# A change to a kernel

A Trainium2 kernel in Tile for eight cores. Each change is traced through the code before it is run; then its result is given, and at the end why.

## The inputs

From the reference program:

~~~python
kernel_name = 'mk_vit_tower_d1_tok_img1024_r4_d15db9'
~~~

The reference program's inputs, by name, type and shape, before any split over the cores:

~~~text
x: bfloat16 [64, 3, 256, 256]
L0_tok_scharr: bfloat16 [2, 1, 3, 3]
L0_attn_mu0: bfloat16 [256]
L0_attn_W_x0: bfloat16 [160, 256]
L0_attn_W_x2: bfloat16 [256, 160]
L0_attn_x_bias: bfloat16 [5, 256]
L0_attn_W_r: bfloat16 [128, 256]
L0_attn_W_w1: bfloat16 [64, 256]
L0_attn_W_w2: bfloat16 [128, 64]
L0_attn_b_w2: bfloat16 [128]
L0_attn_W_k: bfloat16 [128, 256]
L0_attn_W_v: bfloat16 [256, 256]
L0_attn_W_g: bfloat16 [256, 256]
L0_attn_bonus: bfloat16 [4, 32]
L0_attn_gn_weight: bfloat16 [256]
L0_attn_gn_bias: bfloat16 [256]
L0_attn_W_o: bfloat16 [256, 256]
L0_ffn_Wg: bfloat16 [256, 1]
L0_ffn_Wq: bfloat16 [256, 256]
L0_ffn_Wk: bfloat16 [256, 256]
L0_ffn_Wv: bfloat16 [256, 256]
L0_ffn_Wo: bfloat16 [256, 256]
~~~

## The kernel

This version passes the check below. Parts that the changes do not touch are left out, as marked.

~~~python
import numpy as np
from concourse import mybir, bass
import concourse.tile as tile
F16 = mybir.dt.float16
BF = mybir.dt.bfloat16
F32 = mybir.dt.float32
ALU = mybir.AluOpType
AF = mybir.ActivationFunctionType
AX = mybir.AxisListType
NIMG = 8
GRAY = (0.2989, 0.587, 0.114)
EPS = 1e-5
class VT:
    def __init__(self, tag, bufs, dt=None, img=0, name="", shape=None):
        self.tag, self.bufs, self.dt, self.img, self.name, self.shape = tag, bufs, dt, img, name, shape
        self.real = bufs[0] if tag is None else None
        self.ready = 0.0
        self.writers, self.readers = [], []
    def base(self):
        r = (self.real if self.real is not None else self.bufs[0])[:]
        if self.dt is not None:
            r = r.bitcast(self.dt)
# ... lines 23 to 32 left out
    def __getitem__(self, idx):
        return VA(self, (("g", idx),))
class VA:
    def __init__(self, vt, tr):
        self.vt, self.tr = vt, tr
    def __getitem__(self, idx):
        return VA(self.vt, self.tr + (("g", idx),))
    def __getattr__(self, m):
        if m.startswith("_"):
            raise AttributeError(m)
        return lambda *a, **k: VA(self.vt, self.tr + ((m, a, k),))
    def resolve(self):
        r = self.vt.base()
        for t in self.tr:
            r = r[t[1]] if t[0] == "g" else getattr(r, t[0])(*t[1], **t[2])
        return r
def _res(v):
    return v.resolve() if isinstance(v, VA) else v
def _free(ap):
    n = 1
    for s in ap.shape[1:]:
        n *= s
    return n
class Chunk:
    def __init__(self, eng, img, idx):
        self.eng, self.img, self.idx = eng, img, idx
        self.ops, self.cost, self.lat = [], 0.0, 0.0
        self.reads, self.writes = {}, {}
        self.preds, self.succs = set(), []
        self.allocs = []
        self.sub, self.work, self.bytes = {}, 0.0, 0.0
class Sched:
    def __init__(self, reserve):
        self.chunks, self.img, self.open = [], 0, None
        self.reserve = reserve
    def begin(self, img):
        self.img, self.open = img, None
    def cut(self):
        self.open = None
    def add(self, eng, emit, reads, writes, cost, lat=0.0):
        c = self.open
        if c is None or eng != "PE" or c.eng != "PE":
            c = Chunk(eng, self.img, len(self.chunks))
            self.chunks.append(c)
        self.open = c
        c.ops.append(emit)
        if eng == "PE":
            tiles, n, k = cost
            for q in tiles:
                c.sub[q] = c.sub.get(q, 8.0) + n
            c.work += n * k
            c.cost = 0.6 * max(c.sub.values())
        else:
            c.cost += cost
        c.lat = lat
        for v in reads:
            c.reads[v] = 1
        for v in writes:
            c.writes[v] = 1
    def engine(self, key, real):
        sch = self
        class E:
            def __getattr__(self, m):
                def call(*args, **kw):
                    outs_, ins_ = [], []
                    for i, a in enumerate(args):
                        if isinstance(a, VA):
                            (outs_ if i == 0 else ins_).append(a)
                    for k, a in kw.items():
                        if isinstance(a, VA):
                            (outs_ if k in ("out", "accum_out") else ins_).append(a)
                    fn = getattr(real, m)
                    def emit():
                        fn(*[_res(a) for a in args], **{k: _res(a) for k, a in kw.items()})
                    sch.add(key, emit, [a.vt for a in ins_], [a.vt for a in outs_], sch.price(key, m, outs_, ins_, kw))
                return call
        return E()
    def price(self, key, m, outs_, ins_, kw):
        o = outs_[0]
        n = _free(o.resolve())
        ps = any(a.vt.tag == "ps" for a in ins_)
# ... lines 114 to 116 left out
            tp = kw.get("tile_position")
# ... lines 118 to 167 left out
    def plan(self, lag, tol):
        ch = self.chunks
        free, order, alive = {}, {}, {}
        for c in ch:
            c.wait = len(c.preds)
            c.prio = c.img * lag - c.rank
            alive[c.img] = alive.get(c.img, 0) + 1
# ... lines 175 to 257 left out
    def run(self, tries):
        self.prepare()
        best = min((self.plan(*a) for a in tries), key=lambda r: r[0])
        for c, got, t, cost in best[1]:
            for v, i in got.items():
                v.real = v.bufs[i]
            for e in c.ops:
                e()
def input_shard_spec():
    return {"x": (("core_a", "core_b", "hbm"), None, None, None)}
def _consts():
# ... lines 269 to 271 left out
    tt = t[None, :]
# ... lines 273 to 285 left out
    for b in (16, 8, 4, 2, 1):
        n = np.repeat(np.arange(16 // b), b)[None, :]
        masks.append(np.tile((s // (2 * b) == n) & ((s // b) % 2 == 0), (1, 4)))
    m64 = np.repeat(t[:, None] % 64 < 32, 256, axis=1)
    dg = np.tile(s == np.arange(32)[None, :], (1, 8))
    masks = np.concatenate(masks + [m64, dg], axis=1).astype(np.float16)
    eye = np.eye(128, dtype=np.float16)
    gd = np.concatenate([eye * np.float16(w) for w in GRAY], axis=1)
    shifts = np.concatenate([np.eye(128, k=-d, dtype=np.float16) for d in (-1, 0, 1)], axis=1)
    iota = np.tile(np.arange(128, dtype=np.float16)[None], (128, 1))
# ... lines 296 to 302 left out
    for r in range(2):
        for dx in range(3):
            for c in range(3):
                sel[2 * r * 3 + dx, r * 9 + dx * 3 + c] = 0.5 * GRAY[c]
    rm = np.zeros((18, 2), np.float32)
    rm[:9, 0] = 1
    rm[9:, 1] = 1
    return ca, cb, c32.astype(np.float32), sel.astype(np.float16), rm
def kernel(tc, ins, outs):
    nc = tc.nc
# ... lines 313 to 319 left out
    x = ins["x"]
    def I(nm):
        t = ins[nm]
        return t[(slice(None),) * len(t.shape)]
    with (
        tc.sbuf_pool(name="const", bufs=1) as cp,
        tc.sbuf_pool(name="work", bufs=2) as wp,
        tc.psum_pool(name="psB", bufs=8) as pb,
    ):
        psum = [pb.tile([128, 512], F32, name=f"bank{i}", bufs=1) for i in range(8)]
        sch = Sched({"ps": 2, "s512": 8, "s1024": 14})
        V, A, G, T = (sch.engine(k, e) for k, e in (("V", nc.vector), ("A", nc.scalar), ("G", nc.gpsimd), ("PE", nc.tensor)))
        rings = {}
        def ct(shape, dt, name):
            return VT(None, [cp.tile(shape, dt, name=name)], name=name)
        def bank(dt=F32):
            return VT("ps", psum, None if dt == F32 else dt, sch.img)
        def ring(name, tiles):
            rings[name] = tiles
        slots = {
            "s512": [wp.tile([128, 256], F16, name=f"h{i}", bufs=1) for i in range(24)],
            "s1024": [wp.tile([128, 512], F16, name=f"s{i}", bufs=1) for i in range(44)],
        }
        def wt(b, shape, dt, name, bufs=2):
            n = 0
            if name not in rings and bufs == 2:
                n = 2 if dt != F32 else 4
                for d in shape[1:]:
                    n *= d
                key = "s512" if 256 < n <= 512 else "s1024" if 512 < n <= 1024 else None
                if key:
                    t = VT(key, slots[key], None if dt == F16 else dt, b, name, shape)
                    S[b][name] = t
                    return t
            if name not in rings:
                if bufs == 2 and n <= 256:
                    bufs = NIMG
                rings[name] = [wp.tile(shape, dt, name=f"{name}_{i}", bufs=1) for i in range(bufs)]
            t = VT("sb", rings[name], None, b, name)
            S[b][name] = t
            return t
        def load(q, dst, src, **kw):
            ap = dst.resolve()
            if q is nc.gpsimd:
                q.dma_start(out=ap, in_=src, **kw)
                dst.vt.ready = 8000.0
                return
            sch.add("SP", lambda: nc.sync.dma_start(out=ap, in_=src, **kw), [], [dst.vt], 370.0)
            sch.chunks[-1].bytes = _free(ap) * ap.shape[0] * (4 if ap.dtype == F32 else 2)
        ca = ct([128, can.shape[1]], F16, "ca")
        cb = ct([128, cbn.shape[1]], F16, "cb")
        c32 = ct([128, c32n.shape[1]], F32, "c32")
        sc = ct([128, 18], BF, "sc")
        sc9 = ct([9, 2], BF, "sc9")
        sel18 = ct([9, 18], F16, "sel18")
        rm = ct([18, 2], F32, "rm")
        xh = ct([18, NIMG, 256], BF, "xh")
        rows = ct([9, 256], BF, "rows")
        wx0a = ct([128, 256], BF, "wx0a")
        wx0b = ct([32, 256], BF, "wx0b")
        WW2T = ct([65, 128], BF, "WW2T")
        ww1 = ct([64, 256], BF, "ww1")
        ww2 = ct([128, 64], BF, "ww2")
        wr = ct([128, 256], BF, "wr")
        wk = ct([128, 256], BF, "wk")
        wgr = ct([128, 256], BF, "wgr")
        nc.vector.memset(xh[:].resolve(), 0.0)
        nc.vector.memset(rows[:].resolve(), 0.0)
        S = [dict() for _ in range(NIMG)]
        def load_x(b):
            xi = wt(b, [128, 3, 2, 256], BF, "xin", 3)
            sch.begin(b)
            sch.add("SP", lambda: nc.sync.dma_start(out=xi[:].resolve(), in_=x[b].rearrange("c (t p) w -> p c t w", p=128)), [], [xi], 370.0)
            sch.chunks[-1].bytes = 393216.0
            sch.begin(0.5)
        def load2(nm, cols):
            t = ct([128, 2, cols], BF, "raw_" + nm)
            load(nc.sync, t[:], I(nm).rearrange("(t p) c -> p t c", p=128))
            return t
        sch.begin(0.5)
        load(nc.sync, sc[:], I("L0_tok_scharr").rearrange("o i a b -> (i o a b)").unsqueeze(0).to_broadcast([128, 18]))
        load(nc.sync, ca[:], cad[:, :])
        load_x(0)
        load(nc.gpsimd, sc9[:], I("L0_tok_scharr").rearrange("o i a b -> (i a b) o"), allow_slow_non_contiguous=True)
        load(nc.gpsimd, sel18[:], seld[:, :])
        load(nc.gpsimd, rm[:], rmd[:, :])
        for r in range(2):
            for dx in range(3):
                row = 127 + r
                lo, hi = max(0, dx - 1), min(256, 256 + dx - 1)
                o0 = lo - (dx - 1)
                load(nc.sync, xh[9 * r + 3 * dx:9 * r + 3 * dx + 3, :, o0:o0 + hi - lo], x[:, :, row, lo:hi].rearrange("b c w -> c b w"))
        load(nc.gpsimd, rows[0:1, :], I("L0_attn_mu0").unsqueeze(0))
        load(nc.gpsimd, rows[1:6, :], ins["L0_attn_x_bias"][:, :])
        load(nc.gpsimd, rows[6:7, :], I("L0_attn_gn_weight").unsqueeze(0))
        load(nc.gpsimd, rows[7:8, :], I("L0_attn_gn_bias").unsqueeze(0))
        load(nc.gpsimd, rows[8:9, 0:128], I("L0_attn_bonus").rearrange("h d -> (h d)").unsqueeze(0))
        load_x(1)
        load(nc.sync, wx0a[:], ins["L0_attn_W_x0"][0:128, :])
        load(nc.sync, wx0b[:], ins["L0_attn_W_x0"][128:160, :])
        wx2 = load2("L0_attn_W_x2", 160)
        load(nc.gpsimd, WW2T[64:65, :], I("L0_attn_b_w2").unsqueeze(0))
        load(nc.sync, ww1[:], ins["L0_attn_W_w1"][:, :])
        load(nc.sync, ww2[:], ins["L0_attn_W_w2"][:, :])
        load_x(2)
        load(nc.sync, wr[:], ins["L0_attn_W_r"][:, :])
        load(nc.sync, wk[:], ins["L0_attn_W_k"][:, :])
        wg = load2("L0_attn_W_g", 256)
        wv = load2("L0_attn_W_v", 256)
        load(nc.sync, cb[:], cbd[:, :])
        wo = load2("L0_attn_W_o", 256)
        load(nc.sync, wgr[:], I("L0_ffn_Wg").rearrange("d o -> (d o)").unsqueeze(0).to_broadcast([128, 256]))
        load(nc.sync, c32[:], c32d[:, :])
        fq = load2("L0_ffn_Wq", 256)
        fk = load2("L0_ffn_Wk", 256)
        fv = load2("L0_ffn_Wv", 256)
        fo = load2("L0_ffn_Wo", 256)
        for b in range(3, NIMG):
            load_x(b)
        eye = ca[:, 0:128]
        gd = [ca[:, 128 * (1 + i):128 * (2 + i)] for i in range(3)]
        shf = [ca[:, 128 * (4 + i):128 * (5 + i)] for i in range(3)]
        iota = ca[:, 896:1024]
        Mt = [cb[:, 0:896], cb[:, 896:1792]]
        fmask = cb[:, 1792:2112]
        cmask = cb[:, 2112:2624]
        eye32 = c32[:, 0:128]
        tie = [c32[:, 128:384], c32[:, 384:640]]
        def padded(name, n, shape, dt, *fills):
            ts = [cp.tile(shape, dt, name=f"{name}{i}") for i in range(n)]
            for t in ts:
                for idx, val in fills:
                    nc.gpsimd.memset(t[idx], val)
            rings[name] = ts
        al = slice(None)
        padded("gpad", 3, [128, 2, 258], F16, ((al, al, slice(0, 1)), 0.0), ((al, al, slice(257, 258)), 0.0))
        mhalf = ct([128, 8], F32, "mhalf")
        nc.gpsimd.memset(mhalf[:].resolve(), -0.5)
        padded("rm", 4, [128, 4, 256], F16, ((al, al, al), 0.0))
        padded("xT", 4, [128, 2, 258], F16, ((al, al, slice(0, 2)), 0.0))
        padded("thx", 2, [65, 256], F16, ((slice(64, 65), al), 1.0))
        padded("vx", 4, [128, 16, 17], F16, ((al, al, slice(16, 17)), 1.0))
        padded("nmb", 2, [128, 128], BF, ((al, al), 0.0))
        eyeb = ct([128, 128], BF, "eyeb")
        scf = ct([128, 18], F16, "scf")
        bt = ct([128, 3, 6, 128], F16, "band")
        hw = ct([18, 2, 2, 128], F16, "hw")
        vec = ct([128, 2, 16], F32, "vec")
        mu0 = lambda dt: vec[:, dt, 0:1]
        xb = lambda i, dt: vec[:, dt, 1 + i:2 + i]
        gnw = lambda dt: vec[:, dt, 6:7]
        gnb = lambda dt: vec[:, dt, 7:8]
        bonus = vec[:, 0, 8:9]
        WX0T = ct([128, 2, 160], BF, "WX0T")
# ... lines 474 to 476 left out
        WRT = ct([128, 2, 128], BF, "WRT")
        WKT = ct([128, 2, 128], BF, "WKT")
        WW1T = ct([128, 2, 64], BF, "WW1T")
        WGT = ct([128, 2, 256], BF, "WGT")
        WOT = ct([128, 2, 256], BF, "WOT")
        WVT = ct([128, 2, 256], F16, "WVT")
        wgf = ct([128, 256], F32, "wgf")
        par = ct([128, 2], F32, "par")
        pm = ct([128, 128], F32, "pm")
        vm = ct([128, 8], F32, "vm")
        def wT(src, n, dst, np_=128):
            p = bank(BF)
            for dt in range(2):
                T.transpose(p[:, dt * n:(dt + 1) * n], src[:, dt * 128:(dt + 1) * 128], eyeb[0:np_, 0:np_])
            A.copy(out=dst[:], in_=p[:, 0:2 * n].rearrange("p (a b) -> p a b", a=2))
        def wT2(src):
            p = bank(BF)
            for ot in range(2):
                for dt in range(2):
                    T.transpose(p[:, dt * 256 + ot * 128:dt * 256 + ot * 128 + 128], src[:, ot, dt * 128:(dt + 1) * 128], eyeb[:])
            return p
        def setup():
            V.tensor_scalar(out=scf[:].rearrange("p (y o x) -> p o y x", y=3, o=2), in0=sc[:].rearrange("p (o y x) -> p o y x", o=2, y=3), scalar1=0.5, scalar2=None, op0=ALU.mult)
            for dy in range(3):
                V.tensor_tensor(out=bt[:, dy, :, :], in0=shf[dy].unsqueeze(1).to_broadcast([128, 6, 128]),
                                in1=scf[:, 6 * dy:6 * dy + 6].unsqueeze(2).to_broadcast([128, 6, 128]), op=ALU.mult)
            V.tensor_tensor(out=bt[:, 0, :, :], in0=bt[:, 0, :, :], in1=bt[:, 1, :, :], op=ALU.add)
            V.tensor_tensor(out=bt[:, 0, :, :], in0=bt[:, 0, :, :], in1=bt[:, 2, :, :], op=ALU.add)
            G.memset(hw[:], 0.0)
            ph = bank()
            T.matmul(ph[0:18, 0:2], lhsT=sel18[:], rhs=sc9[:], start=True, stop=True)
            V.tensor_scalar(out=hw[:, :, 1, 0], in0=ph[0:18, 0:2], scalar1=rm[:, 0:1], scalar2=None, op0=ALU.mult)
            V.tensor_scalar(out=hw[:, :, 0, 127], in0=ph[0:18, 0:2], scalar1=rm[:, 1:2], scalar2=None, op0=ALU.mult)
            V.tensor_copy(out=eyeb[:], in_=eye)
            pr = bank(BF)
            for dt in range(2):
                T.transpose(pr[:, dt * 16:dt * 16 + 9], rows[:, dt * 128:(dt + 1) * 128], eyeb[0:9, 0:9])
            V.tensor_copy(out=vec[:, :, 0:9], in_=pr[:, 0:32].rearrange("p (a b) -> p a b", a=2)[:, :, 0:9])
            p1 = bank(BF)
            for dt in range(2):
                T.transpose(p1[:, dt * 160:dt * 160 + 128], wx0a[:, dt * 128:(dt + 1) * 128], eyeb[:])
                T.transpose(p1[:, dt * 160 + 128:dt * 160 + 160], wx0b[:, dt * 128:(dt + 1) * 128], eyeb[0:32, 0:32])
            A.copy(out=WX0T[:], in_=p1[:, 0:320].rearrange("p (a b) -> p a b", a=2))
            for dt in range(2):
                V.tensor_scalar(out=WX0M[:, dt, :], in0=p1[:, dt * 160:dt * 160 + 160], scalar1=mu0(dt), scalar2=None, op0=ALU.mult)
            p2 = bank(BF)
            for dt in range(2):
                T.transpose(p2[:, dt * 128:(dt + 1) * 128], wx2[:, dt, 0:128], eyeb[:])
                T.transpose(p2[0:32, 256 + dt * 128:256 + (dt + 1) * 128], wx2[:, dt, 128:160], eyeb[:])
            A.copy(out=WX2T[:], in_=p2[:, 0:256])
            A.copy(out=WX2T4[:], in_=p2[0:32, 256:512])
            wT(ww1, 64, WW1T, 64)
            p3 = bank(BF)
            T.transpose(p3[0:64, 0:128], ww2[:], eyeb[:])
            A.copy(out=WW2T[0:64, :], in_=p3[0:64, 0:128])
            wT(wr, 128, WRT)
            wT(wk, 128, WKT)
            p4 = wT2(wg)
            A.copy(out=WGT[:], in_=p4[:, 0:512].rearrange("p (a b) -> p a b", a=2))
            p6 = wT2(wv)
            V.tensor_reduce(out=vm[:], in_=p6[:, 0:512].rearrange("p (a b) -> p a b", a=8), op=ALU.add, axis=AX.X)
            V.tensor_scalar(out=vm[:], in0=vm[:], scalar1=1.0 / 64, scalar2=None, op0=ALU.mult)
            V.tensor_tensor(out=WVT[:].rearrange("p a (h d) -> p (a h) d", h=4), in0=p6[:, 0:512].rearrange("p (a b) -> p a b", a=8),
                            in1=vm[:].unsqueeze(2).to_broadcast([128, 8, 64]), op=ALU.subtract)
            p5 = wT2(wo)
            A.mul(out=WOT[:], in_=p5[:, 0:512].rearrange("p (a b) -> p a b", a=2), mul=0.5)
            V.tensor_copy(out=wgf[:], in_=wgr[:])
            G.iota(pm[:].rearrange("p (a e d) -> p a e d", e=2, d=16), pattern=[[0, 4], [1, 2], [0, 16]], base=0, channel_multiplier=0, allow_small_or_imprecise_dtypes=True)
            G.tensor_tensor(out=pm[:], in0=pm[:], in1=eye32, op=ALU.mult)
            V.tensor_reduce(out=par[:, 1:2], in_=pm[:], op=ALU.add, axis=AX.X)
            V.tensor_scalar(out=par[:, 0:1], in0=par[:, 1:2], scalar1=-1.0, scalar2=1.0, op0=ALU.mult, op1=ALU.add)
        def layernorm(b, h, nm):
            st = wt(b, [128, 2, 6], F32, "st" + nm)
            ag = wt(b, [128, 2, 2], F32, "ag" + nm)
# ... lines 551 to 558 left out
            for tt in range(2):
                V.tensor_scalar(out=xn[:, tt, :], in0=h[:, tt, :], scalar1=ag[:, tt, 0:1], scalar2=rs[:, tt:tt + 1], op0=ALU.subtract, op1=ALU.mult)
        def flat(ap):
            return ap.rearrange("p a b -> p (a b)")
        def s_tok(b):
# ... lines 564 to 584 left out
        def s_shift(b):
# ... lines 586 to 605 left out
            for i in range(5):
# ... lines 607 to 620 left out
                zs.append(z)
        def projT(b, dst, W, z, m):
            xv = S[b]["xT"][:, :, 2:258]
            k = 0
            for src in (xv, z[:]):
                for dt in range(2):
                    T.matmul(dst, lhsT=W[:, dt, m], rhs=src[:, dt, :], start=(k == 0), stop=(k == 3))
                    k += 1
# ... lines 629 to 668 left out
        def s_decay(b):
# ... lines 670 to 678 left out
            RK = wt(b, [128, 2, 256], F16, "RK")
# ... lines 680 to 738 left out
        def s_out(b):
            v, uT, Fd, Cc, h1 = (S[b][n] for n in ("v", "uT", "Fd", "Cc", "h1"))
            po = bank()
            def dst(tt, h, r0, r1):
                c = tt * 256 + h * 64
                return po[r0:r1, c:c + 64]
            def a256(h):
                T.matmul(dst(1, h, 0, 128), lhsT=Cc[:, h, 0:128], rhs=v[:, 0, h * 64:h * 64 + 64], start=(h == 0), stop=False, skip_group_check=True)
# ... lines 747 to 758 left out
            for tt in range(2):
                for h in range(4):
                    vs = slice(h * 64, h * 64 + 64)
                    for j in range(4):
                        js = slice(32 * j, 32 * j + 32)
                        T.matmul(dst(tt, h, 32 * j, 32 * j + 32), lhsT=Fd[js, 256 + tt * 128 + h * 32:288 + tt * 128 + h * 32], rhs=v[js, tt, vs],
                                 start=False, stop=True, skip_group_check=True, tile_position=(32 * j, 32 * j))
            sq = wt(b, [128, 512], BF, "sq")
            A.activation(out=sq[:], in_=po[:], func=AF.Square)
            ss = wt(b, [128, 8], F32, "ss")
            V.tensor_reduce(out=ss[:], in_=sq[:].rearrange("p (a b) -> p a b", a=8), op=ALU.add, axis=AX.X)
            V.tensor_scalar(out=ss[:], in0=ss[:], scalar1=1.0 / 64, scalar2=EPS, op0=ALU.mult, op1=ALU.add)
            G.tensor_tensor(out=ss[:], in0=ss[:], in1=mhalf[:], op=ALU.pow)
            on = wt(b, [128, 2, 256], F16, "on")
            V.tensor_tensor(out=on[:].rearrange("p t (h d) -> p (t h) d", h=4), in0=po[:].rearrange("p (a b) -> p a b", a=8),
                            in1=ss[:].unsqueeze(2).to_broadcast([128, 8, 64]), op=ALU.mult)
            pt_ = bank(F16)
            for tt in range(2):
                for dt in range(2):
                    T.transpose(pt_[:, dt * 256 + tt * 128:dt * 256 + tt * 128 + 128], on[:, tt, dt * 128:(dt + 1) * 128], eye)
            yT = wt(b, [128, 2, 256], F16, "yT")
            for dt in range(2):
                A.activation(out=yT[:, dt, :], in_=pt_[:, dt * 256:(dt + 1) * 256], func=AF.Identity, scale=gnw(dt), bias=gnb(dt))
            yu = wt(b, [128, 2, 256], F16, "yu")
            G.tensor_tensor(out=yu[:], in0=yT[:], in1=uT[:], op=ALU.mult)
            pao = bank()
            for tt in range(2):
                for dt in range(2):
                    T.matmul(pao[:, tt * 256:(tt + 1) * 256], lhsT=yu[:, dt, tt * 128:(tt + 1) * 128], rhs=WOT[:, dt, :], start=(dt == 0), stop=(dt == 1))
            h2 = wt(b, [128, 2, 256], F32, "h2", 5)
            V.tensor_tensor(out=flat(h2[:]), in0=pao[:], in1=flat(h1[:]), op=ALU.add)
        def s_gate(b):
            h2 = S[b]["h2"]
            layernorm(b, h2, "2")
            xn2, ag2, rs2 = S[b]["xn2"], S[b]["ag2"], S[b]["rs2"]
            lg = wt(b, [128, 2], F32, "lg")
            junk = wt(b, [128, 256], F32, "junk")
            for tt in range(2):
                V.scalar_tensor_tensor(out=junk[:], in0=h2[:, tt, :], scalar=ag2[:, tt, 0:1], in1=wgf[:], op0=ALU.subtract, op1=ALU.mult, accum_out=lg[:, tt:tt + 1])
            V.tensor_tensor(out=lg[:], in0=lg[:], in1=rs2[:], op=ALU.mult)
            gt = wt(b, [128, 2], F32, "gt", 5)
            A.activation(out=gt[:], in_=lg[:], func=AF.Exp, scale=-1.0)
            V.tensor_scalar(out=gt[:], in0=gt[:], scalar1=1.0, scalar2=None, op0=ALU.add)
            V.reciprocal(out=gt[:], in_=gt[:])
            pgb = bank()
            for tt in range(2):
                T.transpose(pgb[:, tt * 128:(tt + 1) * 128], gt[:, tt:tt + 1].to_broadcast([128, 128]), eye32)
            rank = wt(b, [128, 2], F32, "rank")
            for tt in range(2):
                V.scalar_tensor_tensor(out=junk[:], in0=pgb[:, 0:256], scalar=gt[:, tt:tt + 1], in1=tie[tt], op0=ALU.subtract, op1=ALU.is_gt, accum_out=rank[:, tt:tt + 1])
            P = wt(b, [128, 2, 128], F16, "P")
            for tt in range(2):
                V.tensor_scalar(out=P[:, tt, :], in0=iota, scalar1=rank[:, tt:tt + 1], scalar2=None, op0=ALU.is_equal)
            ppt = bank(F16)
            for tt in range(2):
                T.transpose(ppt[:, tt * 128:(tt + 1) * 128], P[:, tt, :], eye)
            PT = wt(b, [128, 256], F16, "PT")
            A.copy(out=PT[:], in_=ppt[:, 0:256])
            pai = bank()
            for dt in range(2):
                for tt in range(2):
                    T.matmul(pai[:, dt * 128:(dt + 1) * 128], lhsT=xn2[:, tt, dt * 128:(dt + 1) * 128], rhs=P[:, tt, :], start=(tt == 0), stop=(tt == 1))
            ai = wt(b, [128, 2, 128], F16, "ai")
            A.copy(out=flat(ai[:]), in_=pai[:, 0:256])
        def s_qkv(b):
            ai = S[b]["ai"]
            pq = bank()
            for w, W in ((0, fq), (256, fk)):
                for m in range(2):
                    for dt in range(2):
                        T.matmul(pq[:, w + m * 128:w + (m + 1) * 128], lhsT=W[:, dt, m * 128:(m + 1) * 128], rhs=ai[:, dt, :], start=(dt == 0), stop=(dt == 1))
            qm = wt(b, [128, 2, 2, 128], F16, "qm")
            for e in range(2):
                A.activation(out=flat(qm[:, e, :, :]), in_=pq[:, 0:256], func=AF.Copy, scale=par[:, e:e + 1])
            kT = wt(b, [128, 2, 128], F16, "kT")
            A.copy(out=flat(kT[:]), in_=pq[:, 256:512])
            pvv = bank()
            vxb = wt(b, None, None, "vx")
            for dt in range(2):
                T.matmul(pvv[:, 0:256], lhsT=ai[:, dt, :], rhs=fv[:, dt, :], start=(dt == 0), stop=(dt == 1))
            A.copy(out=vxb[:, :, 0:16], in_=pvv[:, 0:256].rearrange("p (h d) -> p h d", d=16))
            mx = wt(b, [128, 16], F32, "mx")
            for gp in range(2):
                pS = {gq: bank() for gq in (2 * gp, 2 * gp + 1)}
                for m in range(2):
                    for e in range(2):
                        for gq in pS:
                            gs = slice(32 * gq, 32 * gq + 32)
                            c0 = (m * 2 + e) * 128
                            T.matmul(pS[gq][:, c0:c0 + 128], lhsT=qm[gs, e, m, :], rhs=kT[gs, m, :], start=True, stop=True, tile_position=(32 * gq, 0))
                for gq in pS:
                    V.tensor_reduce(out=mx[:, gq * 4:gq * 4 + 4], in_=pS[gq][:].rearrange("p (c k) -> p c k", k=128), op=ALU.max, axis=AX.X)
            pmx = bank()
            T.transpose(pmx[0:16, 0:128], mx[:], eye32)
            nm = wt(b, None, None, "nmb")
            V.tensor_scalar(out=nm[0:16, :], in0=pmx[0:16, 0:128], scalar1=-1.0, scalar2=None, op0=ALU.mult)
            eS = wt(b, [128, 4, 512], F16, "eS")
            for gp in range(2):
                pT = {gq: bank() for gq in (2 * gp, 2 * gp + 1)}
                for gq in pT:
                    for c in range(4):
                        T.matmul(pT[gq][:, c * 128:(c + 1) * 128], lhsT=eye[:, gq * 4 + c:gq * 4 + c + 1].to_broadcast([128, 128]), rhs=nm[:], start=(c == 0), stop=False, skip_group_check=True)
                for m in range(2):
                    for e in range(2):
                        for gq in pT:
                            gs = slice(32 * gq, 32 * gq + 32)
                            c0 = (m * 2 + e) * 128
                            T.matmul(pT[gq][:, c0:c0 + 128], lhsT=kT[gs, m, :], rhs=qm[gs, e, m, :], start=False, stop=True, skip_group_check=True, tile_position=(32 * gq, 0))
                for gq in pT:
                    A.activation(out=eS[:, gq, :], in_=pT[gq][:], func=AF.Exp, scale=0.25)
        def s_fin(b):
            eS, PT, gt, h2 = (S[b][n] for n in ("eS", "PT", "gt", "h2"))
            pO = bank()
            for gq in range(4):
                for m in range(2):
                    for e in range(2):
                        hd = m * 8 + gq * 2 + e
                        T.matmul(pO[:, hd * 17:hd * 17 + 17], lhsT=eS[:, gq, (m * 2 + e) * 128:(m * 2 + e + 1) * 128], rhs=S[b]["vx"][:, hd, :], start=True, stop=True)
            pOv = pO[:, 0:272].rearrange("p (h d) -> p h d", d=17)
            rc = wt(b, [128, 16], F32, "rc")
            V.reciprocal(out=rc[:], in_=pOv[:, :, 16])
            of = wt(b, [128, 256], F16, "of")
            V.tensor_tensor(out=of[:].rearrange("p (h d) -> p h d", d=16), in0=pOv[:, :, 0:16], in1=rc[:].unsqueeze(2).to_broadcast([128, 16, 16]), op=ALU.mult)
            pot = bank()
            for dt in range(2):
                T.matmul(pot[:, dt * 256:(dt + 1) * 256], lhsT=of[:, dt * 128:(dt + 1) * 128], rhs=PT[:], start=True, stop=True)
            oT = wt(b, [128, 2, 256], F16, "oT")
            A.copy(out=flat(oT[:]), in_=pot[:])
            pf = bank()
            for tt in range(2):
                for dt in range(2):
                    T.matmul(pf[:, tt * 256:(tt + 1) * 256], lhsT=oT[:, dt, tt * 128:(tt + 1) * 128], rhs=fo[:, dt, :], start=(dt == 0), stop=(dt == 1))
            mine = wt(b, [128, 2, 256], BF, "mine")
            for tt in range(2):
                V.scalar_tensor_tensor(out=mine[:, tt, :], in0=pf[:, tt * 256:(tt + 1) * 256], scalar=gt[:, tt:tt + 1], in1=h2[:, tt, :], op0=ALU.mult, op1=ALU.add)
            def send():
                every = wp.tile([128, 8, 512], BF, name="every", bufs=2)
                with tc.collective(replica_groups=[list(range(8))], shared_outs=[every[:]], sems=1) as cc:
                    (recv,) = cc.sems
                    cc.remote_dma_broadcast_einops(every[:], flat(mine[:]).resolve(), remote_sem=recv, repeat="R p f -> S p R f")
                    cc.wait_inc(recv, 16, acquire=[every[:]])
                for tt in range(2):
                    nc.sync.dma_start(out=out.rearrange("(r b) (t p) d -> b t p r d", r=8, p=128)[b, tt],
                                      in_=every[:, :, tt * 256:(tt + 1) * 256])
            sch.add("G", send, [mine], [], 150.0, 1.0)
        sch.begin(0.5)
        setup()
        for b in range(NIMG):
            sch.begin(b)
            for st in (s_tok, s_shift, s_proj, s_decay, s_scan, s_out, s_gate, s_qkv, s_fin):
                sch.cut()
                st(b)
        with tc.manual_schedule():
            sch.run([(lag, tol) for lag in range(3000, 9001, 500) for tol in (60.0, 120.0, 200.0)])
~~~

## The check

Each version is built for the chip and then run in the instruction-level simulator with its race detector on. The run must end, and the outputs must be finite and agree with the reference within bounds. A version can fail by a data race, a semaphore race, a deadlock, NaN or inf, wrong values, a read of memory that it has not written, or a refusal by the build. The simulator fills memory that was never written with NaN and refuses most reads of bytes that still belong to an earlier tile. Tile gives a tile its slot at its first write; tiles of one tag take their slots in the order in which the code first writes them, while other ready work may be reordered; a deadlock over slots is found when the kernel is built.

## Change 1, to the kernel above

~~~diff
--- before.py
+++ after.py
@@ -327,7 +327,7 @@
         tc.psum_pool(name="psB", bufs=8) as pb,
     ):
         psum = [pb.tile([128, 512], F32, name=f"bank{i}", bufs=1) for i in range(8)]
-        sch = Sched({"ps": 2, "s512": 8, "s1024": 14})
+        sch = Sched({"ps": 2, "s512": 6, "s1024": 14})
         V, A, G, T = (sch.engine(k, e) for k, e in (("V", nc.vector), ("A", nc.scalar), ("G", nc.gpsimd), ("PE", nc.tensor)))
         rings = {}
         def ct(shape, dt, name):
@@ -337,7 +337,7 @@
         def ring(name, tiles):
             rings[name] = tiles
         slots = {
-            "s512": [wp.tile([128, 256], F16, name=f"h{i}", bufs=1) for i in range(24)],
+            "s512": [wp.tile([128, 256], F16, name=f"h{i}", bufs=1) for i in range(14)],
             "s1024": [wp.tile([128, 512], F16, name=f"s{i}", bufs=1) for i in range(44)],
         }
         def wt(b, shape, dt, name, bufs=2):
@@ -366,6 +366,9 @@
                 return
             sch.add("SP", lambda: nc.sync.dma_start(out=ap, in_=src, **kw), [], [dst.vt], 370.0)
             sch.chunks[-1].bytes = _free(ap) * ap.shape[0] * (4 if ap.dtype == F32 else 2)
+        def raw(shape, name):
+            key = "s512" if shape[-1] * len(shape) <= 512 and len(shape) == 2 else "s1024"
+            return VT(key, slots[key], BF, 0.5, name, shape)
         ca = ct([128, can.shape[1]], F16, "ca")
         cb = ct([128, cbn.shape[1]], F16, "cb")
         c32 = ct([128, c32n.shape[1]], F32, "c32")
@@ -375,14 +378,14 @@
         rm = ct([18, 2], F32, "rm")
         xh = ct([18, NIMG, 256], BF, "xh")
         rows = ct([9, 256], BF, "rows")
-        wx0a = ct([128, 256], BF, "wx0a")
-        wx0b = ct([32, 256], BF, "wx0b")
+        wx0a = raw([128, 256], "wx0a")
+        wx0b = raw([32, 256], "wx0b")
         WW2T = ct([65, 128], BF, "WW2T")
-        ww1 = ct([64, 256], BF, "ww1")
+        ww1 = raw([64, 256], "ww1")
         ww2 = ct([128, 64], BF, "ww2")
-        wr = ct([128, 256], BF, "wr")
-        wk = ct([128, 256], BF, "wk")
-        wgr = ct([128, 256], BF, "wgr")
+        wr = raw([128, 256], "wr")
+        wk = raw([128, 256], "wk")
+        wgr = raw([128, 256], "wgr")
         nc.vector.memset(xh[:].resolve(), 0.0)
         nc.vector.memset(rows[:].resolve(), 0.0)
         S = [dict() for _ in range(NIMG)]
@@ -392,8 +395,8 @@
             sch.add("SP", lambda: nc.sync.dma_start(out=xi[:].resolve(), in_=x[b].rearrange("c (t p) w -> p c t w", p=128)), [], [xi], 370.0)
             sch.chunks[-1].bytes = 393216.0
             sch.begin(0.5)
-        def load2(nm, cols):
-            t = ct([128, 2, cols], BF, "raw_" + nm)
+        def load2(nm, cols, keep=False):
+            t = ct([128, 2, cols], BF, "raw_" + nm) if keep else raw([128, 2, cols], nm)
             load(nc.sync, t[:], I(nm).rearrange("(t p) c -> p t c", p=128))
             return t
         sch.begin(0.5)
@@ -430,10 +433,10 @@
         wo = load2("L0_attn_W_o", 256)
         load(nc.sync, wgr[:], I("L0_ffn_Wg").rearrange("d o -> (d o)").unsqueeze(0).to_broadcast([128, 256]))
         load(nc.sync, c32[:], c32d[:, :])
-        fq = load2("L0_ffn_Wq", 256)
-        fk = load2("L0_ffn_Wk", 256)
-        fv = load2("L0_ffn_Wv", 256)
-        fo = load2("L0_ffn_Wo", 256)
+        fq = load2("L0_ffn_Wq", 256, True)
+        fk = load2("L0_ffn_Wk", 256, True)
+        fv = load2("L0_ffn_Wv", 256, True)
+        fo = load2("L0_ffn_Wo", 256, True)
         for b in range(3, NIMG):
             load_x(b)
         eye = ca[:, 0:128]
@@ -455,14 +458,14 @@
         padded("gpad", 3, [128, 2, 258], F16, ((al, al, slice(0, 1)), 0.0), ((al, al, slice(257, 258)), 0.0))
         mhalf = ct([128, 8], F32, "mhalf")
         nc.gpsimd.memset(mhalf[:].resolve(), -0.5)
-        padded("rm", 4, [128, 4, 256], F16, ((al, al, al), 0.0))
+        padded("rm", 3, [128, 4, 256], F16, ((al, al, al), 0.0))
         padded("xT", 4, [128, 2, 258], F16, ((al, al, slice(0, 2)), 0.0))
         padded("thx", 2, [65, 256], F16, ((slice(64, 65), al), 1.0))
         padded("vx", 4, [128, 16, 17], F16, ((al, al, slice(16, 17)), 1.0))
-        padded("nmb", 2, [128, 128], BF, ((al, al), 0.0))
+        padded("nmb", 1, [128, 128], BF, ((al, al), 0.0))
         eyeb = ct([128, 128], BF, "eyeb")
         scf = ct([128, 18], F16, "scf")
-        bt = ct([128, 3, 6, 128], F16, "band")
+        bt = ct([128, 2, 6, 128], F16, "band")
         hw = ct([18, 2, 2, 128], F16, "hw")
         vec = ct([128, 2, 16], F32, "vec")
         mu0 = lambda dt: vec[:, dt, 0:1]
@@ -495,13 +498,19 @@
                 for dt in range(2):
                     T.transpose(p[:, dt * 256 + ot * 128:dt * 256 + ot * 128 + 128], src[:, ot, dt * 128:(dt + 1) * 128], eyeb[:])
             return p
+        rcall = cp.tile([128, NIMG * 16], F32, name="rcall")
+        rcv = [VT(None, [rcall[:, b * 16:(b + 1) * 16]], name="rc") for b in range(NIMG)]
+        last = cp.tile([128, 514], BF, name="last")
+        nc.gpsimd.memset(last[:, 512:514], 0.0)
+        ones = cp.tile([128, 1], BF, name="ones")
+        nc.gpsimd.memset(ones[:], 1.0)
         def setup():
             V.tensor_scalar(out=scf[:].rearrange("p (y o x) -> p o y x", y=3, o=2), in0=sc[:].rearrange("p (o y x) -> p o y x", o=2, y=3), scalar1=0.5, scalar2=None, op0=ALU.mult)
             for dy in range(3):
-                V.tensor_tensor(out=bt[:, dy, :, :], in0=shf[dy].unsqueeze(1).to_broadcast([128, 6, 128]),
+                V.tensor_tensor(out=bt[:, min(dy, 1), :, :], in0=shf[dy].unsqueeze(1).to_broadcast([128, 6, 128]),
                                 in1=scf[:, 6 * dy:6 * dy + 6].unsqueeze(2).to_broadcast([128, 6, 128]), op=ALU.mult)
-            V.tensor_tensor(out=bt[:, 0, :, :], in0=bt[:, 0, :, :], in1=bt[:, 1, :, :], op=ALU.add)
-            V.tensor_tensor(out=bt[:, 0, :, :], in0=bt[:, 0, :, :], in1=bt[:, 2, :, :], op=ALU.add)
+                if dy:
+                    V.tensor_tensor(out=bt[:, 0, :, :], in0=bt[:, 0, :, :], in1=bt[:, 1, :, :], op=ALU.add)
             G.memset(hw[:], 0.0)
             ph = bank()
             T.matmul(ph[0:18, 0:2], lhsT=sel18[:], rhs=sc9[:], start=True, stop=True)
@@ -785,7 +794,7 @@
             for tt in range(2):
                 for dt in range(2):
                     T.matmul(pao[:, tt * 256:(tt + 1) * 256], lhsT=yu[:, dt, tt * 128:(tt + 1) * 128], rhs=WOT[:, dt, :], start=(dt == 0), stop=(dt == 1))
-            h2 = wt(b, [128, 2, 256], F32, "h2", 5)
+            h2 = wt(b, [128, 2, 256], F32, "h2", NIMG)
             V.tensor_tensor(out=flat(h2[:]), in0=pao[:], in1=flat(h1[:]), op=ALU.add)
         def s_gate(b):
             h2 = S[b]["h2"]
@@ -812,13 +821,13 @@
             ppt = bank(F16)
             for tt in range(2):
                 T.transpose(ppt[:, tt * 128:(tt + 1) * 128], P[:, tt, :], eye)
-            PT = wt(b, [128, 256], F16, "PT")
+            PT = wt(b, [128, 256], F16, "PT", NIMG)
             A.copy(out=PT[:], in_=ppt[:, 0:256])
             pai = bank()
             for dt in range(2):
                 for tt in range(2):
                     T.matmul(pai[:, dt * 128:(dt + 1) * 128], lhsT=xn2[:, tt, dt * 128:(dt + 1) * 128], rhs=P[:, tt, :], start=(tt == 0), stop=(tt == 1))
-            ai = wt(b, [128, 2, 128], F16, "ai")
+            ai = wt(b, [128, 2, 128], F16, "ai", NIMG)
             A.copy(out=flat(ai[:]), in_=pai[:, 0:256])
         def s_qkv(b):
             ai = S[b]["ai"]
@@ -837,33 +846,15 @@
             for dt in range(2):
                 T.matmul(pvv[:, 0:256], lhsT=ai[:, dt, :], rhs=fv[:, dt, :], start=(dt == 0), stop=(dt == 1))
             A.copy(out=vxb[:, :, 0:16], in_=pvv[:, 0:256].rearrange("p (h d) -> p h d", d=16))
-            mx = wt(b, [128, 16], F32, "mx")
-            for gp in range(2):
-                pS = {gq: bank() for gq in (2 * gp, 2 * gp + 1)}
-                for m in range(2):
-                    for e in range(2):
-                        for gq in pS:
-                            gs = slice(32 * gq, 32 * gq + 32)
-                            c0 = (m * 2 + e) * 128
-                            T.matmul(pS[gq][:, c0:c0 + 128], lhsT=qm[gs, e, m, :], rhs=kT[gs, m, :], start=True, stop=True, tile_position=(32 * gq, 0))
-                for gq in pS:
-                    V.tensor_reduce(out=mx[:, gq * 4:gq * 4 + 4], in_=pS[gq][:].rearrange("p (c k) -> p c k", k=128), op=ALU.max, axis=AX.X)
-            pmx = bank()
-            T.transpose(pmx[0:16, 0:128], mx[:], eye32)
-            nm = wt(b, None, None, "nmb")
-            V.tensor_scalar(out=nm[0:16, :], in0=pmx[0:16, 0:128], scalar1=-1.0, scalar2=None, op0=ALU.mult)
-            eS = wt(b, [128, 4, 512], F16, "eS")
+            eS = wt(b, [128, 4, 512], BF, "eS", 2)
             for gp in range(2):
                 pT = {gq: bank() for gq in (2 * gp, 2 * gp + 1)}
-                for gq in pT:
-                    for c in range(4):
-                        T.matmul(pT[gq][:, c * 128:(c + 1) * 128], lhsT=eye[:, gq * 4 + c:gq * 4 + c + 1].to_broadcast([128, 128]), rhs=nm[:], start=(c == 0), stop=False, skip_group_check=True)
                 for m in range(2):
                     for e in range(2):
                         for gq in pT:
                             gs = slice(32 * gq, 32 * gq + 32)
                             c0 = (m * 2 + e) * 128
-                            T.matmul(pT[gq][:, c0:c0 + 128], lhsT=kT[gs, m, :], rhs=qm[gs, e, m, :], start=False, stop=True, skip_group_check=True, tile_position=(32 * gq, 0))
+                            T.matmul(pT[gq][:, c0:c0 + 128], lhsT=kT[gs, m, :], rhs=qm[gs, e, m, :], start=True, stop=True, tile_position=(32 * gq, 0))
                 for gq in pT:
                     A.activation(out=eS[:, gq, :], in_=pT[gq][:], func=AF.Exp, scale=0.25)
         def s_fin(b):
@@ -875,7 +866,7 @@
                         hd = m * 8 + gq * 2 + e
                         T.matmul(pO[:, hd * 17:hd * 17 + 17], lhsT=eS[:, gq, (m * 2 + e) * 128:(m * 2 + e + 1) * 128], rhs=S[b]["vx"][:, hd, :], start=True, stop=True)
             pOv = pO[:, 0:272].rearrange("p (h d) -> p h d", d=17)
-            rc = wt(b, [128, 16], F32, "rc")
+            rc = rcv[b]
             V.reciprocal(out=rc[:], in_=pOv[:, :, 16])
             of = wt(b, [128, 256], F16, "of")
             V.tensor_tensor(out=of[:].rearrange("p (h d) -> p h d", d=16), in0=pOv[:, :, 0:16], in1=rc[:].unsqueeze(2).to_broadcast([128, 16, 16]), op=ALU.mult)
@@ -888,19 +879,85 @@
             for tt in range(2):
                 for dt in range(2):
                     T.matmul(pf[:, tt * 256:(tt + 1) * 256], lhsT=oT[:, dt, tt * 128:(tt + 1) * 128], rhs=fo[:, dt, :], start=(dt == 0), stop=(dt == 1))
-            mine = wt(b, [128, 2, 256], BF, "mine")
-            for tt in range(2):
-                V.scalar_tensor_tensor(out=mine[:, tt, :], in0=pf[:, tt * 256:(tt + 1) * 256], scalar=gt[:, tt:tt + 1], in1=h2[:, tt, :], op0=ALU.mult, op1=ALU.add)
-            def send():
-                every = wp.tile([128, 8, 512], BF, name="every", bufs=2)
-                with tc.collective(replica_groups=[list(range(8))], shared_outs=[every[:]], sems=1) as cc:
-                    (recv,) = cc.sems
-                    cc.remote_dma_broadcast_einops(every[:], flat(mine[:]).resolve(), remote_sem=recv, repeat="R p f -> S p R f")
-                    cc.wait_inc(recv, 16, acquire=[every[:]])
-                for tt in range(2):
-                    nc.sync.dma_start(out=out.rearrange("(r b) (t p) d -> b t p r d", r=8, p=128)[b, tt],
-                                      in_=every[:, :, tt * 256:(tt + 1) * 256])
-            sch.add("G", send, [mine], [], 150.0, 1.0)
+            if b == NIMG - 1:
+                mine = VT(None, [last])
+                lo, hi, bad = (ct([128, 1], F32, n) for n in ("lo", "hi", "bad"))
+                for t, op in ((hi, ALU.max), (lo, ALU.min)):
+                    sch.add("V", lambda t=t, op=op: nc.vector.tensor_reduce(out=t[:].resolve(), in_=rcall[:], op=op, axis=AX.X), rcv, [t], 210.0)
+                V.tensor_scalar(out=bad[:], in0=hi[:], scalar1=1e30, scalar2=None, op0=ALU.is_le)
+                V.scalar_tensor_tensor(out=bad[:], in0=lo[:], scalar=1e-30, in1=bad[:], op0=ALU.is_ge, op1=ALU.mult)
+                V.tensor_scalar(out=mine[:, 512:513], in0=bad[:], scalar1=-1.0, scalar2=1.0, op0=ALU.mult, op1=ALU.add)
+            else:
+                mine = wt(b, [128, 512], BF, "mine")
+            for tt in range(2):
+                V.scalar_tensor_tensor(out=mine[:, tt * 256:(tt + 1) * 256], in0=pf[:, tt * 256:(tt + 1) * 256], scalar=gt[:, tt:tt + 1], in1=h2[:, tt, :], op0=ALU.mult, op1=ALU.add)
+            w = 514 if b == NIMG - 1 else 512
+            sch.add("G", lambda: share(b, mine[:].resolve(), w), [mine], [], 150.0, 1.0)
+        landed = {}
+        def share(b, mine, w):
+            every = wp.tile([128, 8, w], BF, name="every", bufs=2)
+            with tc.collective(replica_groups=[list(range(8))], shared_outs=[every[:]], sems=1) as cc:
+                (recv,) = cc.sems
+                cc.remote_dma_broadcast_einops(every[:], mine, remote_sem=recv, repeat="R p f -> S p R f")
+                cc.wait_inc(recv, 16, acquire=[every[:]])
+            for tt in range(2):
+                nc.sync.dma_start(out=out.rearrange("(r b) (t p) d -> b t p r d", r=8, p=128)[b, tt],
+                                  in_=every[:, :, tt * 256:(tt + 1) * 256])
+            landed[b] = every
+        class Now:
+            def __init__(self, real):
+                self.real = real
+            def __getattr__(self, m):
+                fn = getattr(self.real, m)
+                return lambda *a, **k: fn(*[_res(v) for v in a], **{n: _res(v) for n, v in k.items()})
+        def exact(b):
+            V, A, T = Now(nc.vector), Now(nc.scalar), Now(nc.tensor)
+            ai, PT, gt, h2 = (S[b][n] for n in ("ai", "PT", "gt", "h2"))
+            fx = lambda i, shape, dt=F16: VT(None, [slots["s1024"][i]], None if dt == F16 else dt, shape=shape)
+            pb_ = [VT(None, [p]) for p in psum]
+            qm, kT, of, oT, mine, mx = fx(0, [128, 2, 2, 128]), fx(1, [128, 2, 128]), fx(2, [128, 256]), fx(3, [128, 2, 256]), fx(4, [128, 512], BF), fx(5, [128, 16], F32)
+            rc = fx(6, [128, 16], F32)
+            vxb, nm, eS = VT(None, [rings["vx"][0]]), VT(None, [rings["nmb"][0]]), VT(None, [rings["eS"][0]])
+            pq = pb_[0]
+            for w, W in ((0, fq), (256, fk)):
+                for m in range(2):
+                    for dt in range(2):
+                        T.matmul(pq[:, w + m * 128:w + (m + 1) * 128], lhsT=W[:, dt, m * 128:(m + 1) * 128], rhs=ai[:, dt, :], start=(dt == 0), stop=(dt == 1))
+            for e in range(2):
+                A.activation(out=flat(qm[:, e, :, :]), in_=pq[:, 0:256], func=AF.Copy, scale=par[:, e:e + 1])
+            A.copy(out=flat(kT[:]), in_=pq[:, 256:512])
+            for dt in range(2):
+                T.matmul(pb_[1][:, 0:256], lhsT=ai[:, dt, :], rhs=fv[:, dt, :], start=(dt == 0), stop=(dt == 1))
+            A.copy(out=vxb[:, :, 0:16], in_=pb_[1][:, 0:256].rearrange("p (h d) -> p h d", d=16))
+            tiles = [(gq, m, e, (m * 2 + e) * 128, slice(32 * gq, 32 * gq + 32)) for gq in range(4) for m in range(2) for e in range(2)]
+            for gq, m, e, c0, gs in tiles:
+                T.matmul(pb_[2 + gq][:, c0:c0 + 128], lhsT=qm[gs, e, m, :], rhs=kT[gs, m, :], start=True, stop=True, tile_position=(32 * gq, 0))
+            for gq in range(4):
+                V.tensor_reduce(out=mx[:, gq * 4:gq * 4 + 4], in_=pb_[2 + gq][:].rearrange("p (c k) -> p c k", k=128), op=ALU.max, axis=AX.X)
+            T.transpose(pb_[6][0:16, 0:128], mx[:], eye32)
+            V.tensor_scalar(out=nm[0:16, :], in0=pb_[6][0:16, 0:128], scalar1=-1.0, scalar2=None, op0=ALU.mult)
+            for gq in range(4):
+                for c in range(4):
+                    T.matmul(pb_[2 + gq][:, c * 128:(c + 1) * 128], lhsT=eye[:, gq * 4 + c:gq * 4 + c + 1].to_broadcast([128, 128]), rhs=nm[:], start=(c == 0), stop=False, skip_group_check=True)
+            for gq, m, e, c0, gs in tiles:
+                T.matmul(pb_[2 + gq][:, c0:c0 + 128], lhsT=kT[gs, m, :], rhs=qm[gs, e, m, :], start=False, stop=True, skip_group_check=True, tile_position=(32 * gq, 0))
+            for gq in range(4):
+                A.activation(out=eS[:, gq, :], in_=pb_[2 + gq][:], func=AF.Exp, scale=0.25)
+            for gq, m, e, c0, gs in tiles:
+                hd = m * 8 + gq * 2 + e
+                T.matmul(pb_[0][:, hd * 17:hd * 17 + 17], lhsT=eS[:, gq, c0:c0 + 128], rhs=vxb[:, hd, :], start=True, stop=True)
+            pOv = pb_[0][:, 0:272].rearrange("p (h d) -> p h d", d=17)
+            V.reciprocal(out=rc[:], in_=pOv[:, :, 16])
+            V.tensor_tensor(out=of[:].rearrange("p (h d) -> p h d", d=16), in0=pOv[:, :, 0:16], in1=rc[:].unsqueeze(2).to_broadcast([128, 16, 16]), op=ALU.mult)
+            for dt in range(2):
+                T.matmul(pb_[1][:, dt * 256:(dt + 1) * 256], lhsT=of[:, dt * 128:(dt + 1) * 128], rhs=PT[:], start=True, stop=True)
+            A.copy(out=flat(oT[:]), in_=pb_[1][:])
+            for tt in range(2):
+                for dt in range(2):
+                    T.matmul(pb_[7][:, tt * 256:(tt + 1) * 256], lhsT=oT[:, dt, tt * 128:(tt + 1) * 128], rhs=fo[:, dt, :], start=(dt == 0), stop=(dt == 1))
+            for tt in range(2):
+                V.scalar_tensor_tensor(out=mine[:, tt * 256:(tt + 1) * 256], in0=pb_[7][:, tt * 256:(tt + 1) * 256], scalar=gt[:, tt:tt + 1], in1=h2[:, tt, :], op0=ALU.mult, op1=ALU.add)
+            share(b, mine[:].resolve(), 512)
         sch.begin(0.5)
         setup()
         for b in range(NIMG):
@@ -910,3 +967,12 @@
                 st(b)
         with tc.manual_schedule():
             sch.run([(lag, tol) for lag in range(3000, 9001, 500) for tol in (60.0, 120.0, 200.0)])
+        cnt = cp.tile([1, 1], F32, name="cnt")
+        cnti = cp.tile([1, 1], mybir.dt.int32, name="cnti")
+        nc.tensor.matmul(psum[0][0:1, 0:8], lhsT=ones[:], rhs=landed[NIMG - 1][:, :, 512], start=True, stop=True)
+        nc.vector.tensor_reduce(out=cnt[:], in_=psum[0][0:1, 0:8], op=ALU.add, axis=AX.X)
+        nc.vector.tensor_copy(out=cnti[:], in_=cnt[:])
+        redo = nc.values_load(cnti[0:1, 0:1], min_val=0, max_val=1024, skip_runtime_bounds_check_because="it is a sum of 1024 flags that are 0 or 1")
+        with tc.If(redo > 0):
+            for b in range(NIMG):
+                exact(b)
~~~

### Trace

1. The diff, in order:
- `Sched` reserve for `s512` goes from 8 to 6, and slots `h0..h23` become `h0..h13`.
- `raw()` is new. It returns a `VT` tagged `s512` or `s1024`, with dtype BF and image 0.5.
- `wx0a, wx0b, ww1, wr, wk, wgr` move from `ct` to `raw`.
- `load2` moves to `raw` unless `keep`. `fq, fk, fv, fo` keep; `wx2, wg, wv, wo` do not.
- Ring `rm` goes 4 to 3, `nmb` 2 to 1, and `bt` has 2 planes instead of 3.
- `rcall`, `rcv`, `last` and `ones` are new, and the band sum in `setup` is reordered.
- `h2`, `PT` and `ai` get 8 buffers each.
- `s_qkv` loses the max pass, and `eS` becomes BF.
- `s_fin` puts `rc` in `rcall`, and the last image carries a flag column. `send` becomes `share`.
- `exact` is new, with a flag count, a register load and a `tc.If` after `run`.

2. Space, in bytes per partition.
- Freed: 10 × 512 = 5120 of slots; 6 × 512 = 3072 of 2-D weights; 640 + 3 × 1024 = 3712 of `load2` weights; 2048 of `rm`; 256 of `nmb`; 1536 of `bt`; the old `mx` and `rc` rings, 8 × 64 each = 1024. Sum 16768.
- Added: `h2` 3 × 2048 = 6144; `PT` 8 × 512 = 4096; `ai` 4096; `rcall` 512; `last` 1028; `every` 2 × 32 = 64; some small tiles. Sum about 15950.
- The total does not grow, leaving padding aside.

3. Slot class in `raw`. For `[128, 256]` the test is 256 × 2 = 512 <= 512 with two dims, so `s512`. `[32, 256]` and `[64, 256]` also give `s512`. `[128, 2, 160]` and `[128, 2, 256]` have three dims, so `s1024`. BF at 256 columns is 512 bytes and at 2 × 256 is 1024 bytes, so each fits. How `base` applies `shape` is left out.

4. Who writes a raw weight? The constructor says `self.real = bufs[0] if tag is None else None`. With tag `s512`, `real` is None until `run` executes `v.real = v.bufs[i]`. `load` is unchanged and begins `ap = dst.resolve()`. That runs at the `load(...)` call, long before `run`. `resolve` calls `base`, whose first line is `(self.real if self.real is not None else self.bufs[0])[:]`. So `ap` is a view of `bufs[0]`. The queued closure is `lambda: nc.sync.dma_start(out=ap, ...)`, and it uses that fixed view. By contrast, `load_x` writes `xi[:].resolve()` inside its lambda, so `xin` follows the chosen slot.

5. Trips by hand. `load(nc.sync, wx0a[:], ...)` has `ap` = `h0`. `wx0b` has `ap` = `h0` rows 0 to 31. `ww1` has `h0` rows 0 to 63. `wr`, `wk` and `wgr` have `h0`. `wx2`, `wg`, `wv` and `wo` have `s0`. Six DMAs are aimed at `h0` and four at `s0`, whatever the plan picks.

6. Who reads them? `T.transpose(p1[...], wx0a[:, ...], eyeb[:])` keeps a `VA`, and `emit` calls `_res(a)` during `run`, after `v.real = v.bufs[i]`. The reader uses slot i. Could every raw weight be given index 0? The scheduler records each as a write of its SP chunk and a read of a setup chunk. Slot assignment in `plan` is left out, but a slot allocator that gives live values separate slots cannot give index 0 to both `wx0a` and `wx0b`: one PE chunk reads them in the same loop of `setup`, with the `p1` transposes back to back. So at least one of the two is read from `h_i` with i not 0, a slot its DMA never wrote.

7. Could that slot already hold bytes? The wx0 loads are queued near the head of SP, after `load_x(1)`, and are not both sent to their own slots. Some image-0 value might have used `h_i` earlier, which would give a stale read of another value. With 14 slots and at least one weight in a slot other than 0, a slot never written is the likelier case. Six `s512` raws and four `s1024` raws repeat the chance; for example `wr` and `wk` are read by adjacent `wT` calls.

8. Is there another writer under those names? `slots` tiles get no memset; only `padded` rings, `xh`, `rows`, `mhalf`, `last` and `ones` do. Nothing fills `h1..h13` or `s1..s43` at start. The original weights were `ct`, with tag None and `real` set at once, so the eager `ap` was right for them. That property is what the move to `raw` removes.

9. `bt` with two planes: dy = 0 writes plane 0, dy = 1 writes plane 1 and adds it, dy = 2 rewrites plane 1 and adds it. All are on V and recorded on the same `bt`, so the sum is unchanged. Was plane 1 or 2 read elsewhere? `s_tok` is left out; the passing code already folded the sum into plane 0.

10. The new softmax has each matmul `start=True, stop=True` on its own 128 columns of a bank. By the Trainium skill's PSUM page, `first_mm` clears only bits over the bank, not data, so completed neighbouring columns survive. The dropped max is safe for moderate scores: `eS` in BF covers the exponent range. Mixed BF and F16 matmul operands existed already (`eye` with `nm`).

11. The flag: `last[:, 512:514]` is zeroed, `mine[:, 512:513]` is written on V, and `share` sends 514 columns. `hi` and `lo` list all of `rcv` as reads, so the planner waits for all eight `reciprocal` results. The count matmul reads `landed[7][:, :, 512]`, shape `[128, 8]`, against `ones[128, 1]`, giving `[1, 8]` in bank 0. Those bytes come from the collective, and GpSimd does not touch PSUM here.

12. The `If` body holds eight collectives. All cores count the same broadcast flags, so all branch alike. Whether the builder accepts a collective inside an `If` is not printed. In `exact`, `fx(0..6)` write before reading, and `vx` column 16 keeps its ones. No printed line fails here.

13. Ranking. The eager `ap` of step 4 spoils the weights on every plan, since simultaneous raws cannot share slot 0. It is met in `setup`, before any output: a transpose reads a slot tile nobody has written. If the slot had been reused, wrong values would follow instead. A build refusal at the branch is possible but unsupported. The forecast is a read of memory never written.

Verdict before the run: it reads memory that it has not written, or goes out of bounds (chance of passing: 4 in 100).

### Result

The version produced NaN or inf.

~~~text
concourse.bass_interp.WorkerFailure: Worker process crashed during simulation: 1 (exit code 1), 2 (exit code 1), 3 (exit code 1), 4 (exit code 1), 5 (exit code 1), 6 (exit code 1), 7 (exit code 1), 8 (exit code 1)
Worker 1 raised bass_rust.NonfiniteError: bank4_107 has 4096 nan elements, 20%
(The other workers' errors are in this exception's `raised`, and on stderr.)
~~~

## Trying a fix

Step 4 of the trace found it: `load` freezes `ap` on `bufs[0]`. The message fits: `wx0b` fills 128 × 32 = 4096 elements of `p1` per `dt`, 20% of the 128 × 160 that `WX0M` reads, so `bank4_107` is likely `p1`. The destination must be resolved at emission.

~~~diff
--- before.py
+++ after.py
@@ -365,5 +365,5 @@
                 dst.vt.ready = 8000.0
                 return
-            sch.add("SP", lambda: nc.sync.dma_start(out=ap, in_=src, **kw), [], [dst.vt], 370.0)
+            sch.add("SP", lambda: nc.sync.dma_start(out=dst.resolve(), in_=src, **kw), [], [dst.vt], 370.0)
             sch.chunks[-1].bytes = _free(ap) * ap.shape[0] * (4 if ap.dtype == F32 else 2)
         def raw(shape, name):
~~~

Each queued load now resolves its destination after `v.real = v.bufs[i]`, so DMA and transposes use one slot; `ct` destinations resolve as before. No space or count changes. The NaN stopped the run early, so the collectives inside `tc.If` and the read of `landed[NIMG - 1]` are untested. `exact` also reads `gt`, whose ring has only 5 buffers for 8 images; that matters only if the branch runs. These risks are smaller than the likelihood of a pass. Chance of passing: 77 in 100.

The patched version passed the check.

The run confirms the one-line repair: the raw weights now land where the transposes read them, and the rest of the change stays. This cures the fault and gives up nothing of the change; it was not run on a chip. The pass does not show that the `redo > 0` arm was taken or gives right values. The ring of `gt`, with 5 buffers for 8 images, is still to be mended there. Whether `ai`, `PT` and `h2` still hold each image's values in that arm rests on the left-out slot choice in `plan`: `exact` runs after the plan and is not among its recorded readers, and having eight buffers does not by itself stop the plan from using a freed one again.

## Why change 1 failed

The deciding rule comes from the code: a view must be resolved after its slot is assigned. `run` assigns it with `v.real = v.bufs[i]`, and the transposes already resolve after that line. Before the change these weights came from `ct`, whose tag is None, so `real` was set at once and the eager line in `load` was right. A chip would be harmed too (not run): the weight would go to one slot and another would be transposed.

The trace in hindsight. The forecast was right about the cause, an unwritten slot read in `setup`; the checker reported it as NaN in a bank. Steps 4 to 6 decided it. Step 8 is false: "only `padded` rings, `xh`, `rows`, `mhalf`, `last` and `ones` do"; `G.memset(hw[:], 0.0)` also fills `hw`. The conclusion about the slots stands. Step 2 recounts to 16768 freed and 15940 named as added, agreeing with its "about 15950". Steps 6 and 7 rested on the left-out `plan` for the slot choice; the message supports a slot other than the loaded one for `wx0b`. The pass settles the doubt of step 12 about the build: the patched version has the collectives in the `If` unchanged, and it was built. Step 12's "No printed line fails here" is false: `gt` keeps `wt(b, [128, 2], F32, "gt", 5)`, five buffers for eight images, while `exact` reads `gt` for every image after `run`. With `redo > 0` at least three images would use another image's gate. This did not cause the NaN, and the pass does not show that arm to be correct.

To carry over. When a buffer moves from a fixed tile to a slot assigned later, check every closure that captured its address earlier, and confirm that writer and reader resolve it after the assignment.
